# Attention output projection: the handshake semaphores `wo_ready` and `wo_added` start from a count of one, and their waits take one form for every group

A Trainium2 kernel in raw Bass, reviewed for correctness before it was run.

## The reference

~~~python
import numpy as np
import jax
import jax.numpy as jnp
def _softmax(x, axis=-1):
    return jax.nn.softmax(x, axis=axis)
def _gelu(x):
    return jax.nn.gelu(x, approximate=True)
def _silu(x):
    return jax.nn.silu(x)
def _sigmoid(x):
    return jax.nn.sigmoid(x)
def _layernorm(x, axis=-1, eps=1e-05):
    m = jnp.mean(x, axis=axis, keepdims=True)
    v = jnp.var(x, axis=axis, keepdims=True)
    return (x - m) / jnp.sqrt(v + eps)
def _scatter_add(tgt, idx, src, axis=0):
    return tgt.at[idx].add(src)
def _segment_sum(src, seg, n):
    return jax.ops.segment_sum(src, seg, n)
kernel_name = 'mk_xattn_ffn_d2_seqx_r8_e76bcb'
def setup_inputs(seed: int=0):
    np.random.seed(seed)
    _w = jnp.asarray
    def _rec_inputs():
        import jax
        import jax.numpy as jnp
        _rk = jax.random.key(seed)
        x = 0.01048 + 0.1018 * jax.random.normal(jax.random.fold_in(_rk, 1), (4, 256, 256), jnp.float32)
        _lenS = 256 - jax.random.randint(jax.random.fold_in(_rk, 7), (4,), 0, max(1, 256 // 4) + 1, jnp.int32)
        _lenS2 = 256 - jax.random.randint(jax.random.fold_in(_rk, 8), (4,), 0, max(1, 256 // 4) + 1, jnp.int32)
        _ctx_512P = jax.random.normal(jax.random.fold_in(_rk, 11), (4, 16, 64), jnp.float32)
        _ctx_512c = jax.random.dirichlet(jax.random.fold_in(_rk, 511), 0.3 * jnp.ones((16,), jnp.float32), (4, 256))
        _ctx_512t = jnp.einsum('bsk,bkd->bsd', _ctx_512c, _ctx_512P)
        _ctx_512t = _ctx_512t * jax.lax.rsqrt(jnp.mean(jnp.square(_ctx_512t)) + 1e-12) * 0.953939
        ctx_512 = -0.000292821 + 1.00034 * (_ctx_512t + 0.3 * jax.random.normal(jax.random.fold_in(_rk, 611), (4, 256, 64), jnp.float32))
        return (x, ctx_512)
    x, ctx_512 = _rec_inputs()
    def _L0_xattn_setup():
        import jax, jax.numpy as jnp
        import numpy as np
        LRELU_ALPHA = 0.2
        MASK_VAL = -10000000000.0
        B, N, F_IN = (4, 256, 64)
        H, F_OUT = (8, 32)
        F_HID = H * F_OUT
        def gat_layer(x, adj, W, a_self, a_neigh, b):
            feat = jnp.einsum('nf,hfo->hno', x, W)
            attn_self = jnp.einsum('hno,ho->hn', feat, a_self)
            attn_neigh = jnp.einsum('hno,ho->hn', feat, a_neigh)
            e = attn_self[:, :, None] + attn_neigh[:, None, :]
            e = jax.nn.leaky_relu(e, LRELU_ALPHA)
            e = e + MASK_VAL * (1.0 - adj)[None, :, :]
            alpha = jax.nn.softmax(e, axis=-1)
            out = jnp.einsum('hnm,hmo->hno', alpha, feat) + b[:, None, :]
            out = jnp.transpose(out, (1, 0, 2)).reshape(out.shape[1], -1)
            return jax.nn.elu(out)
        key = jax.random.key(seed)
        ks = jax.random.split(key, 10)
        feats = jax.random.normal(ks[0], (B, N, F_IN), dtype=jnp.float32)
        a = (jax.random.uniform(ks[1], (B, N, N)) < 0.01).astype(jnp.float32)
        adj = jnp.maximum(a, jnp.eye(N, dtype=jnp.float32)[None])
        s0 = 1.0 / np.sqrt(F_IN)
        s1 = 1.0 / np.sqrt(F_HID)
        return {'feats': feats, 'adj': adj, 'W0': jax.random.normal(ks[2], (H, F_IN, F_OUT), dtype=jnp.float32) * s0, 'a_self0': jax.random.normal(ks[3], (H, F_OUT), dtype=jnp.float32) * 0.1, 'a_neigh0': jax.random.normal(ks[4], (H, F_OUT), dtype=jnp.float32) * 0.1, 'b0': jnp.zeros((H, F_OUT), dtype=jnp.float32), 'W1': jax.random.normal(ks[5], (H, F_HID, F_OUT), dtype=jnp.float32) * s1, 'a_self1': jax.random.normal(ks[6], (H, F_OUT), dtype=jnp.float32) * 0.1, 'a_neigh1': jax.random.normal(ks[7], (H, F_OUT), dtype=jnp.float32) * 0.1, 'b1': jnp.zeros((H, F_OUT), dtype=jnp.float32)}
    _L0_xattn_all = _L0_xattn_setup()
    _L0_xattn_in = {k: v for k, v in _L0_xattn_all.items() if k in ('W0', 'a_self0', 'a_neigh0', 'b0', 'W1', 'a_self1', 'a_neigh1', 'b1')}
    del _L0_xattn_all
    def _L0_ffn_setup():
        import jax, jax.numpy as jnp
        import numpy as np
        NUM_EXPERTS = 8
        TOP_K = 2
        HIDDEN = 256
        INTER = 512
        GATE_MULT = 0.5
        DOWN_MULT = 0.25
        key = jax.random.key(seed)
        k1, k2, k3, k4, k5 = jax.random.split(key, 5)
        s_h = 1.0 / np.sqrt(HIDDEN)
        s_i = 1.0 / np.sqrt(INTER)
        return {'hidden_states': jax.random.normal(k1, (4, 256, HIDDEN), dtype=jnp.float32), 'w_router': jax.random.normal(k2, (HIDDEN, NUM_EXPERTS), dtype=jnp.float32) * s_h, 'w_gate': jax.random.normal(k3, (NUM_EXPERTS, HIDDEN, INTER), dtype=jnp.float32) * s_h, 'w_up': jax.random.normal(k4, (NUM_EXPERTS, HIDDEN, INTER), dtype=jnp.float32) * s_h, 'w_down': jax.random.normal(k5, (NUM_EXPERTS, INTER, HIDDEN), dtype=jnp.float32) * s_i}
    _L0_ffn_all = _L0_ffn_setup()
    _L0_ffn_in = {k: v for k, v in _L0_ffn_all.items() if k in ('w_router', 'w_gate', 'w_up', 'w_down')}
    del _L0_ffn_all
    def _L1_xattn_setup():
        import jax, jax.numpy as jnp
        import numpy as np
        B, N, D = (16, 256, 64)
        H = 4
        TOP_K_RATIO = 0.3
        key = jax.random.key(seed)
        k1, k2, k3, k4 = jax.random.split(key, 4)
        h = jax.random.normal(k1, (B, N, D), dtype=jnp.float32)
        adj_raw = jax.random.uniform(k2, (B, N, N), dtype=jnp.float32)
        lim = 1.0 / np.sqrt(D)
        Wq = jax.random.uniform(k3, (D, D), minval=-lim, maxval=lim, dtype=jnp.float32)
        Wk = jax.random.uniform(k4, (D, D), minval=-lim, maxval=lim, dtype=jnp.float32)
        gamma_raw = jnp.float32(-0.85)
        return {'h': h, 'adj_raw': adj_raw, 'Wq': Wq, 'Wk': Wk, 'gamma_raw': gamma_raw}
    _L1_xattn_all = _L1_xattn_setup()
    _L1_xattn_in = {k: v for k, v in _L1_xattn_all.items() if k in ('Wq', 'Wk', 'gamma_raw')}
    del _L1_xattn_all
    def _L1_ffn_setup():
        import jax, jax.numpy as jnp
        import numpy as np
        H = 256
        NH = 32
        KVH = 4
        HD = 128
        E = 32
        TOPK = 8
        I = 128
        EPS = 1e-05
        THETA = 10000.0
        def _rmsnorm(x, w, eps=EPS):
            xf = x.astype(jnp.float32)
            var = jnp.mean(xf * xf, axis=-1, keepdims=True)
            return (w * (xf * jax.lax.rsqrt(var + eps))).astype(x.dtype)
        def _rope(x, pos):
            d = x.shape[-1]
            inv_freq = 1.0 / THETA ** (jnp.arange(0, d, 2, dtype=jnp.float32) / d)
            ang = pos.astype(jnp.float32)[:, None] * inv_freq[None, :]
            cos = jnp.cos(ang)[None, :, None, :]
            sin = jnp.sin(ang)[None, :, None, :]
            x1, x2 = jnp.split(x, 2, axis=-1)
            return jnp.concatenate([x1 * cos - x2 * sin, x1 * sin + x2 * cos], axis=-1)
        key = jax.random.key(seed)
        ks = jax.random.split(key, 16)
        s = 0.02
        n = lambda k, shape: jax.random.normal(k, shape, dtype=jnp.float32) * s
        return {'hidden_states': jax.random.normal(ks[0], (1, 64, H), dtype=jnp.float32), 'ln1_w': jnp.ones((H,), jnp.float32), 'ln2_w': jnp.ones((H,), jnp.float32), 'Wq': n(ks[1], (H, NH * HD)), 'Wk': n(ks[2], (H, KVH * HD)), 'Wv': n(ks[3], (H, KVH * HD)), 'Wo': n(ks[4], (NH * HD, H)), 'Wr': n(ks[5], (H, E)), 'expert_bias': jax.random.normal(ks[6], (E,), dtype=jnp.float32) * 0.1, 'Wg': n(ks[7], (E, H, I)), 'Wu': n(ks[8], (E, H, I)), 'Wd': n(ks[9], (E, I, H)), 'Wsg': n(ks[10], (H, I)), 'Wsu': n(ks[11], (H, I)), 'Wsd': n(ks[12], (I, H))}
    _L1_ffn_all = _L1_ffn_setup()
    _L1_ffn_in = {k: v for k, v in _L1_ffn_all.items() if k in ('ln1_w', 'ln2_w', 'Wq', 'Wk', 'Wv', 'Wo', 'Wr', 'expert_bias', 'Wg', 'Wu', 'Wd', 'Wsg', 'Wsu', 'Wsd')}
    del _L1_ffn_all
    return {'x': x, 'ctx_512': ctx_512, 'L0_xattn_W0': _L0_xattn_in['W0'], 'L0_xattn_a_self0': _L0_xattn_in['a_self0'], 'L0_xattn_a_neigh0': _L0_xattn_in['a_neigh0'], 'L0_xattn_b0': _L0_xattn_in['b0'], 'L0_xattn_W1': _L0_xattn_in['W1'], 'L0_xattn_a_self1': _L0_xattn_in['a_self1'], 'L0_xattn_a_neigh1': _L0_xattn_in['a_neigh1'], 'L0_xattn_b1': _L0_xattn_in['b1'], 'L0_ffn_w_router': _L0_ffn_in['w_router'], 'L0_ffn_w_gate': _L0_ffn_in['w_gate'], 'L0_ffn_w_up': _L0_ffn_in['w_up'], 'L0_ffn_w_down': _L0_ffn_in['w_down'], 'L1_xattn_Wq': _L1_xattn_in['Wq'], 'L1_xattn_Wk': _L1_xattn_in['Wk'], 'L1_xattn_gamma_raw': _L1_xattn_in['gamma_raw'], 'L1_ffn_ln1_w': _L1_ffn_in['ln1_w'], 'L1_ffn_ln2_w': _L1_ffn_in['ln2_w'], 'L1_ffn_Wq': _L1_ffn_in['Wq'], 'L1_ffn_Wk': _L1_ffn_in['Wk'], 'L1_ffn_Wv': _L1_ffn_in['Wv'], 'L1_ffn_Wo': _L1_ffn_in['Wo'], 'L1_ffn_Wr': _L1_ffn_in['Wr'], 'L1_ffn_expert_bias': _L1_ffn_in['expert_bias'], 'L1_ffn_Wg': _L1_ffn_in['Wg'], 'L1_ffn_Wu': _L1_ffn_in['Wu'], 'L1_ffn_Wd': _L1_ffn_in['Wd'], 'L1_ffn_Wsg': _L1_ffn_in['Wsg'], 'L1_ffn_Wsu': _L1_ffn_in['Wsu'], 'L1_ffn_Wsd': _L1_ffn_in['Wsd']}
def reference(x, ctx_512, L0_xattn_W0, L0_xattn_a_self0, L0_xattn_a_neigh0, L0_xattn_b0, L0_xattn_W1, L0_xattn_a_self1, L0_xattn_a_neigh1, L0_xattn_b1, L0_ffn_w_router, L0_ffn_w_gate, L0_ffn_w_up, L0_ffn_w_down, L1_xattn_Wq, L1_xattn_Wk, L1_xattn_gamma_raw, L1_ffn_ln1_w, L1_ffn_ln2_w, L1_ffn_Wq, L1_ffn_Wk, L1_ffn_Wv, L1_ffn_Wo, L1_ffn_Wr, L1_ffn_expert_bias, L1_ffn_Wg, L1_ffn_Wu, L1_ffn_Wd, L1_ffn_Wsg, L1_ffn_Wsu, L1_ffn_Wsd):
    import jax
    import jax.numpy as jnp
    def _L0_xattn_ref(feats, adj, W0, a_self0, a_neigh0, b0, W1, a_self1, a_neigh1, b1):
        import jax, jax.numpy as jnp
        import numpy as np
        LRELU_ALPHA = 0.2
        MASK_VAL = -10000000000.0
        B, N, F_IN = (4, 256, 64)
        H, F_OUT = (8, 32)
        F_HID = H * F_OUT
        def gat_layer(x, adj, W, a_self, a_neigh, b):
            feat = jnp.einsum('nf,hfo->hno', x, W)
            attn_self = jnp.einsum('hno,ho->hn', feat, a_self)
            attn_neigh = jnp.einsum('hno,ho->hn', feat, a_neigh)
            e = attn_self[:, :, None] + attn_neigh[:, None, :]
            e = jax.nn.leaky_relu(e, LRELU_ALPHA)
            e = e + MASK_VAL * (1.0 - adj)[None, :, :]
            alpha = jax.nn.softmax(e, axis=-1)
            out = jnp.einsum('hnm,hmo->hno', alpha, feat) + b[:, None, :]
            out = jnp.transpose(out, (1, 0, 2)).reshape(out.shape[1], -1)
            return jax.nn.elu(out)
        def per_graph(x, a):
            h = gat_layer(x, a, W0, a_self0, a_neigh0, b0)
            return gat_layer(h, a, W1, a_self1, a_neigh1, b1)
        return jax.vmap(per_graph)(feats, adj)
    def _L0_ffn_ref(hidden_states, w_router, w_gate, w_up, w_down):
        import jax, jax.numpy as jnp
        import numpy as np
        NUM_EXPERTS = 8
        TOP_K = 2
        HIDDEN = 256
        INTER = 512
        GATE_MULT = 0.5
        DOWN_MULT = 0.25
        orig_shape = hidden_states.shape
        x = hidden_states.reshape(-1, orig_shape[-1])
        router_logits = x @ w_router
        probs = jax.nn.softmax(router_logits, axis=-1)
        top_vals, top_idx = jax.lax.top_k(probs, TOP_K)
        out = jnp.zeros_like(x)
        for e in range(NUM_EXPERTS):
            w_e = jnp.sum(jnp.where(top_idx == e, top_vals, 0.0), axis=-1)
            g = x @ w_gate[e] * GATE_MULT
            u = x @ w_up[e]
            h = jax.nn.silu(g) * u @ w_down[e] * DOWN_MULT
            out = out + w_e[:, None] * h
        return out.reshape(orig_shape)
    def _L1_xattn_ref(h, adj_raw, Wq, Wk, gamma_raw):
        import jax, jax.numpy as jnp
        import numpy as np
        B, N, D = (16, 256, 64)
        H = 4
        TOP_K_RATIO = 0.3
        b, n, dm = h.shape
        d = dm // H
        Q = (h @ Wq.T).reshape(b, n, H, d).transpose(0, 2, 1, 3)
        K = (h @ Wk.T).reshape(b, n, H, d).transpose(0, 2, 1, 3)
        sim = jnp.einsum('bhnd,bhmd->bnm', Q, K) / (jnp.sqrt(jnp.float32(d)) * H)
        k = max(1, int(n * TOP_K_RATIO))
        topk_vals = jax.lax.top_k(sim, k)[0]
        threshold = topk_vals[:, :, -1:]
        sparse_mask = (sim >= threshold).astype(sim.dtype)
        A_learned = jax.nn.sigmoid(sim) * sparse_mask
        A_learned = (A_learned + jnp.swapaxes(A_learned, -1, -2)) * 0.5
        gamma = jax.nn.sigmoid(gamma_raw)
        return (1.0 - gamma) * adj_raw + gamma * A_learned
    def _L1_ffn_ref(hidden_states, ln1_w, ln2_w, Wq, Wk, Wv, Wo, Wr, expert_bias, Wg, Wu, Wd, Wsg, Wsu, Wsd):
        import jax, jax.numpy as jnp
        import numpy as np
        H = 256
        NH = 32
        KVH = 4
        HD = 128
        E = 32
        TOPK = 8
        I = 128
        EPS = 1e-05
        THETA = 10000.0
        def _rmsnorm(x, w, eps=EPS):
            xf = x.astype(jnp.float32)
            var = jnp.mean(xf * xf, axis=-1, keepdims=True)
            return (w * (xf * jax.lax.rsqrt(var + eps))).astype(x.dtype)
        def _rope(x, pos):
            d = x.shape[-1]
            inv_freq = 1.0 / THETA ** (jnp.arange(0, d, 2, dtype=jnp.float32) / d)
            ang = pos.astype(jnp.float32)[:, None] * inv_freq[None, :]
            cos = jnp.cos(ang)[None, :, None, :]
            sin = jnp.sin(ang)[None, :, None, :]
            x1, x2 = jnp.split(x, 2, axis=-1)
            return jnp.concatenate([x1 * cos - x2 * sin, x1 * sin + x2 * cos], axis=-1)
        B, S, _ = hidden_states.shape
        resid = hidden_states
        h = _rmsnorm(hidden_states, ln1_w)
        pos = jnp.arange(S)
        q = (h @ Wq).reshape(B, S, NH, HD)
        k = (h @ Wk).reshape(B, S, KVH, HD)
        v = (h @ Wv).reshape(B, S, KVH, HD)
        q = _rope(q, pos)
        k = _rope(k, pos)
        rep = NH // KVH
        k = jnp.repeat(k, rep, axis=2)
        v = jnp.repeat(v, rep, axis=2)
        scores = jnp.einsum('bqhd,bkhd->bhqk', q, k) / jnp.sqrt(jnp.float32(HD))
        causal = jnp.tril(jnp.ones((S, S), dtype=bool))
        scores = jnp.where(causal[None, None], scores, jnp.float32(-1000000000.0))
        attn = jax.nn.softmax(scores, axis=-1)
        o = jnp.einsum('bhqk,bkhd->bqhd', attn, v).reshape(B, S, NH * HD) @ Wo
        x = resid + o
        resid = x
        h = _rmsnorm(x, ln2_w)
        t = h.reshape(-1, H)
        T = t.shape[0]
        router_scores = jax.nn.sigmoid(t @ Wr)
        _, idx = jax.lax.top_k(router_scores + expert_bias[None, :], TOPK)
        w = jnp.take_along_axis(router_scores, idx, axis=1)
        w = w / jnp.sum(w, axis=-1, keepdims=True)
        wfull = jnp.zeros((T, E), jnp.float32).at[jnp.arange(T)[:, None], idx].set(w)
        g = jnp.einsum('th,ehi->tei', t, Wg)
        u = jnp.einsum('th,ehi->tei', t, Wu)
        act = jax.nn.silu(g) * u
        moe = jnp.einsum('tei,te,eih->th', act, wfull, Wd)
        shared = jax.nn.silu(t @ Wsg) * (t @ Wsu) @ Wsd
        return resid + (moe + shared).reshape(B, S, H)
    x = x + _L0_xattn_ref(ctx_512, _layernorm(x, axis=-1), L0_xattn_W0, L0_xattn_a_self0, L0_xattn_a_neigh0, L0_xattn_b0, L0_xattn_W1, L0_xattn_a_self1, L0_xattn_a_neigh1, L0_xattn_b1)
    x = x + _L0_ffn_ref(_layernorm(x, axis=-1), L0_ffn_w_router, L0_ffn_w_gate, L0_ffn_w_up, L0_ffn_w_down)
    x = x + _L1_xattn_ref(ctx_512, _layernorm(x, axis=-1), L1_xattn_Wq, L1_xattn_Wk, L1_xattn_gamma_raw)
    x = x + _L1_ffn_ref(_layernorm(x, axis=-1), L1_ffn_ln1_w, L1_ffn_ln2_w, L1_ffn_Wq, L1_ffn_Wk, L1_ffn_Wv, L1_ffn_Wo, L1_ffn_Wr, L1_ffn_expert_bias, L1_ffn_Wg, L1_ffn_Wu, L1_ffn_Wd, L1_ffn_Wsg, L1_ffn_Wsu, L1_ffn_Wsd)
    return x
_drawn_inputs = setup_inputs
def setup_inputs(seed=0):
    import zlib
    import numpy as np
    out = dict(_drawn_inputs(seed))
    spreads = {'L0_xattn_b0': (0.0, 0.1),
     'L0_xattn_b1': (0.0, 0.1),
     'L1_ffn_ln1_w': (1.0, 0.6),
     'L1_ffn_ln2_w': (1.0, 0.6)}
    factors = {'L1_ffn_Wq': 8.0,
     'L1_ffn_Wk': 8.0,
     'L1_ffn_Wr': 8.0,
     'L1_ffn_expert_bias': 8.0,
     'L1_ffn_Wg': 8.0,
     'L1_ffn_Wu': 8.0,
     'L1_ffn_Wd': 8.0,
     'L1_ffn_Wsg': 8.0,
     'L1_ffn_Wsu': 8.0,
     'L1_ffn_Wsd': 8.0}
    for name, (base, spread) in spreads.items():
        noise = np.random.default_rng([zlib.crc32(name.encode()), seed]).standard_normal(out[name].shape)
        drawn = base * np.exp(spread * noise) if base else spread * noise
        out[name] = jnp.asarray(drawn.astype(out[name].dtype))
    for name, factor in factors.items():
        out[name] = (out[name] * factor).astype(out[name].dtype)
    return out
~~~

## The kernel before

This version passed the check below.

Parts that the change does not touch are left out, as marked.

~~~python
from contextlib import ExitStack
import numpy as np
import concourse.bass as bass
from concourse import mybir
P = 128
B, N, D = 4, 256, 256
T = B * N // P
NT = N // P
HC = D // P
FC = 64
GH, GO = 8, 32
E0, I0, K0 = 8, 512, 2
E1, I1, K1 = 32, 128, 8
TOPK = int(N * 0.3)
NH, KV, HD = 32, 4, 128
REP = NH // KV
EPS = 1e-5
MASK = 1e10
NEG = 0.2
ROW = 32
TR = ROW + 8
QUAD = 4
F32 = mybir.dt.float32
F32R = mybir.dt.float32r
ALU = mybir.AluOpType
ACT = mybir.ActivationFunctionType
X = mybir.AxisListType.X
# ... lines 28 to 53 left out
def build(nc, x, ctxT, W0, W1, a_self0, a_neigh0, a_self1, a_neigh1, b01,
          w_router, w_gate, w_up, w_down, WqT, WkT, gamma, ln1, ln2, Wq, Wk, Wv, Wo, Wr, ebias,
          Wg, Wu, Wd, ident_in, ind_in, rope_q, rope_k, causal_in, out):
    with ExitStack() as ctx:
        def sb(name, shape, dt=F32):
            return ctx.enter_context(nc.sbuf_tensor(name, shape, dt))
        def sem(name):
            return ctx.enter_context(nc.semaphore(name))
        bank = [ctx.enter_context(nc.psum_tensor(f"bank{i}", [P, 512], F32)) for i in range(8)]
# ... lines 63 to 96 left out
        gate_w = incoming.enter_context(nc.sbuf_tensor("gate_w", [P, 2, HC, I0], F32))
        up_w = incoming.enter_context(nc.sbuf_tensor("up_w", [P, 2, HC, I0], F32))
        down_w = incoming.enter_context(nc.sbuf_tensor("down_w", [P, 2, I0 // P, D], F32))
# ... lines 100 to 105 left out
        def sb_resting(name, shape):
            return resting.enter_context(nc.sbuf_tensor(name, shape, F32))
# ... lines 108 to 115 left out
        def sb_early(name, shape, dt=F32):
            return early.enter_context(nc.sbuf_tensor(name, shape, dt))
# ... lines 118 to 150 left out
        def sb_parts(name, shape):
            return parts.enter_context(nc.sbuf_tensor(name, shape, F32R))
# ... lines 153 to 172 left out
        S = {n: sem(n) for n in (
# ... lines 174 to 190 left out
            "s_ready", "s_shift", "p_exp", "p_inv", "p_norm", "pT_ready", "pT_copied",
            "o_ready", "o_high", "o_copied", "wo_ready", "wo_added",
            "out_done")}
        expert_in = {0: (S["exp_in0"], S["exp_in1"]), 1: (S["moe_in0"], S["moe_in1"])}
# ... lines 195 to 202 left out
        ROUNDS = 4
        UNITS = GH
        QUADS = GH // QUAD
        TURNS = B // 2
        ALL = ROUNDS * UNITS
        ALLQ = ROUNDS * QUADS
        LAST = ALL + 8
        def prep_at(k):
            return {-1: 0, UNITS - 2: 1, 2 * UNITS - 1: 2, 3 * UNITS - 1: 3}.get(k)
        def quad_at(k, lag):
            j = (k - lag - 8) // QUAD
            return j if (k - lag - 8) % QUAD == 0 and 0 <= j < ALLQ else None
        def alphaT_copied(i, k):
            return S["alphaT_dve" if k % 2 else "alphaT_act"], i * (ALL // 2) + (k // 2 + 1)
        Q_BANK, S_BANK, PT_BANK, O_BANK = bank[0:2], bank[2:4], bank[4:6], bank[6:8]
        LN_POOL = (T - 3, T - 2, T - 1)
        AU = REP * B
        PROJ = 2 * (REP + 1)
        def half_at(k, lag):
            h, half = divmod(k - lag, B)
            return (h + 2, (half,)) if 0 <= h < REP - 1 and half < 2 else None
        block = ctx.enter_context(nc.Block())
        @block.sync
        def _(sp):
# ... lines 227 to 246 left out
            with sp.Fori(0, TURNS) as i:
# ... lines 248 to 250 left out
                sp.wait_ge(S["feat_ready"], i * ROUNDS * NT + 2 * NT)
                sp.sem_inc(S["sp_held"])
            def load_expert(which, e, par):
                m = mix[which]
                g, u, d = m["src"]
                I = m["IC"] * P
# ... lines 257 to 261 left out
            def load_experts(which):
# ... lines 263 to 266 left out
                with sp.Fori(0, pairs) as i:
                    for par in range(2):
                        e = i * 2 + (2 + par)
                        sp.wait_ge(m["wlo"], e * 3 - 3)
                        sp.sem_inc(S["sp_held"])
                        load_expert(which, e, par)
                for e in range(2 + 2 * pairs, m["E"]):
# ... lines 274 to 284 left out
            def load_output(g):
                sp.dma_start(wo_g[:], Wo.rearrange("(g r p) n -> g p r n", g=KV, p=P)[
                    bass.ds(g, 1)].rearrange("g p r n -> p (g r) n")).then_inc(S["wo_in"], 16)
            with sp.Fori(0, KV - 1) as g:
                sp.wait_ge(S["wqk_lo"], 2 * g + 2)
                sp.sem_inc(S["sp_held"])
                load_output(g)
                sp.wait_ge(S["wo_lo"], g + 1)
                sp.wait_ge(S["v_ready"], 2 * g + 2)
                sp.sem_inc(S["sp_held"])
                load_projections(g + 1)
            sp.wait_ge(S["wqk_lo"], 2 * KV)
            load_output(KV - 1)
            sp.wait_ge(S["q_sin"], KV * PROJ)
            sp.wait_ge(S["q_ready"], KV * PROJ)
            sp.wait_ge(S["v_ready"], KV * 2)
            load_experts(1)
            for half in range(2):
# ... lines 303 to 307 left out
        def _(pe):
# ... lines 309 to 321 left out
            def graph_attention():
                FEAT, MISC, ZB, PTB, OB = bank[0], bank[1], bank[2:4], bank[4:6], bank[6:8]
                pe.wait_ge(S["wa_done"], 1)
                pe.wait_ge(S["sim_copied"], T)
                with pe.Fori(0, TURNS) as i:
# ... lines 327 to 331 left out
                    def prep(r):
                        layer, p = divmod(r, 2)
                        if layer == 0:
                            pe.wait_ge(S[f"ctx_in{p}"], i * 16 + 16)
                        else:
                            pe.wait_ge(S["g_elu"], i * ALLQ + QUADS * (p + 1))
                        if r >= 1:
                            pe.wait_ge(S["st_copied"], i * ROUNDS * 3 + 3 * r)
                        ks, src = sources(r)
                        wat = (lambda c: wat0[:]) if layer == 0 else (lambda c: wat1[:, c, :])
                        was = (lambda c: was0[:]) if layer == 0 else (lambda c: was1[:, c, :])
                        pe.sem_inc(S["pe_held"])
                        for c in range(ks):
                            mm = pe.matmul(MISC[0:TR, 0:N], wat(c), src(c), start=c == 0, stop=c == ks - 1)
# ... lines 346 to 350 left out
                    def features(r, nt):
                        if nt == 0 and r >= 1:
                            pe.wait_ge(S["feat_copied"], i * ROUNDS + r)
                        elif nt == 0:
                            pe.wait_ge(S["x1_added"], i * 4 + 1)
                        ks, src = sources(r)
                        w = (lambda c: w0[:]) if r < 2 else (lambda c: w1[:, c, :])
                        for c in range(ks):
                            mm = pe.matmul(FEAT[:, nt * D:nt * D + D], src(c)[:, nt * P:nt * P + P],
# ... lines 360 to 424 left out
            def turn_norm(which, w=None):
                for t in range(T + 2):
# ... lines 427 to 433 left out
                    if w is not None and t >= 2:
                        E = w.shape[2]
# ... lines 436 to 441 left out
            def mixture(which):
                m = mix[which]
                IC, steps = m["IC"], 2 * m["E"]
                GB, UB, DB = bank[0:2], bank[2:4], bank[4:8]
                def gate_up(s, mod):
                    half, par = mod % 2, mod // 2
                    if half == 0:
                        pe.wait_ge(m["wlo"], 3 * (s // 2) + 3 if isinstance(s, int) else (s // 2) * 3 + 3)
                    for ic in range(IC):
                        q = s * IC + ic
                        if not isinstance(s, int) or q >= 2:
                            pe.wait_ge(m["hid"], q - 1)
                        qp = (mod * IC + ic) % 2
# ... lines 455 to 461 left out
                def down(s, mod):
                    pe.wait_ge(m["hid"], s * IC + IC)
                    if not isinstance(s, int) or s >= 2:
                        pe.wait_ge(m["acc"], s * 2 - 2)
                    for j in range(4):
# ... lines 467 to 473 left out
                def body(s, mod):
                    if not isinstance(s, int) or s + 1 < steps:
                        gate_up(s + 1, (mod + 1) % 4)
                    down(s, mod)
# ... lines 478 to 491 left out
            def attention():
# ... lines 493 to 506 left out
                def values(g):
                    pe.wait_ge(S["wkv_in"], g * 32 + 32)
                    pe.sem_inc(S["pe_held"])
                    for half in range(2):
                        for j in range(4):
                            t = 4 * half + j
                            for c in range(HC):
                                mm = pe.matmul(S_BANK[half][:, j * HD:j * HD + HD], actT[:, c, t * P:t * P + P],
                                               wv_g[:, c, :], start=c == 0, stop=c == HC - 1)
                        mm.then_inc(S["v_ready"], 1)
                def group(g, last):
                    def scores(k):
                        h, b = divmod(k, B)
                        if b % 2 == 0:
                            pe.wait_ge(S["q_rot"], g * PROJ + (2 * (h + 1) + b // 2 + 1))
                        if k < 2:
                            pe.wait_ge(S["v_copied"], g * 2 + (k + 1))
                        if k >= 2:
                            pe.wait_ge(S["s_shift"], g * AU + (k - 1))
                        for nt in range(NT):
                            mm = pe.matmul(S_BANK[k % 2][:, nt * P:nt * P + (nt + 1) * P],
                                           qT[:, h % 2, b * N + nt * P:b * N + nt * P + P],
                                           kT[:, b * N:b * N + (nt + 1) * P], start=True, stop=True)
                        mm.then_inc(S["s_ready"], 1)
                    def turn(k):
                        pe.wait_ge(S["p_norm"], g * AU + (k + 1))
                        if k >= 2:
                            pe.wait_ge(S["pT_copied"], g * AU + (k - 1))
                        elif not isinstance(g, int):
                            pe.wait_ge(S["wo_added"], g * (T // 2))
                        for j in range(3):
                            mm = pe.transpose(PT_BANK[k % 2][:, j * P:j * P + P], prob[:, k % 4, j * P:j * P + P], ident[:])
                        mm.then_inc(S["pT_ready"], 1)
                    def weigh(k):
                        b = k % B
                        pe.wait_ge(S["pT_copied"], g * AU + (k + 1))
                        if k >= 2:
                            pe.wait_ge(S["o_copied"], g * AU + (k - 1))
                        pe.matmul(O_BANK[k % 2][:, 0:N], vt[:, b * NT, :], probT[:, k % 2, 0:N],
                                  start=True, stop=False)
                        pe.matmul(O_BANK[k % 2][:, P:N], vt[:, b * NT + 1, :], probT[:, k % 2, N:N + P],
                                  start=False, stop=True).then_inc(S["o_ready"], 1)
                    def project_out(pairs):
                        for j in pairs:
                            if j >= 2:
                                pe.wait_ge(S["wo_added"], g * (T // 2) + (j - 1))
                            for u in range(2):
                                t = 2 * j + u
                                for h in range(REP):
                                    mm = split_product(
                                        pe, PT_BANK[j % 2][:, u * D:u * D + D],
                                        [oT[r][h][:, t * P:t * P + P] for r in range(2)],
                                        [wo_r[:, r, h, :] for r in range(2)], h == 0, h == REP - 1)
                            mm.then_inc(S["wo_ready"], 1)
                    for k in range(AU + 3):
                        if k == 0:
                            scores(0)
                        if k + 1 < AU:
                            scores(k + 1)
                        if (q := half_at(k, 0)) is not None:
                            project(g, *q)
                        if k == AU and not last:
                            keys(g + 1)
                        if 0 <= k - 2 < AU:
                            turn(k - 2)
                        if 0 <= k - 3 < AU:
                            weigh(k - 3)
                    if not last:
                        values(g + 1)
                    pe.wait_ge(S["o_copied"], g * AU + AU)
                    pe.wait_ge(S["wo_lo"], g + 1)
                    project_out((0, 1))
                    if not last:
                        project(g + 1, 1)
                    project_out((2, 3))
                values(0)
                pe.wait_ge(S["actT_lo"], 4)
                keys(0)
                project(0, 1)
                with pe.Fori(0, KV - 1) as g:
                    group(g, False)
                group(KV - 1, True)
            similarity()
            pe.wait_ge(S["const_in"], 16 * 6)
            graph_attention()
            turn_norm(0, wr0)
            mixture(0)
            symmetric()
            turn_norm(1)
            attention()
            turn_norm(2, wr1)
            mixture(1)
        @block.scalar
        def _(act):
            chain = Chain(act, S["act_chain"])
            def roots(src, scale):
                act.activation(sd[:], src, ACT.Sqrt, bias=eps[:, 0:1], scale=scale).then_inc(S["sd_done"], 1)
            def graph_attention():
                FEAT, ZB, PTB = bank[0], bank[2:4], bank[4:6]
                with act.Fori(0, TURNS) as i:
                    def copy_features(r):
# ... lines 608 to 656 left out
            def high_parts(which, e, par):
                m = mix[which]
                IC = m["IC"]
                act.wait_ge(expert_in[which][par], e * 24 + (48 - 24 * par))
                if not isinstance(e, int) or e >= 2:
                    act.wait_ge(m["down"], e * 4 - 4)
                I = IC * P
                for w, r in ((gate_w[:, par, :, 0:I], gate_r[:, par, 0, :, 0:I]),
                             (up_w[:, par, :, 0:I], up_r[:, par, 0, :, 0:I]),
                             (down_w[:, par, 0:IC, :], down_r[:, par, 0, 0:IC, :])):
                    act.activation(r, w, ACT.Copy).then_inc(m["whi"], 1)
            def mixture(which):
                m = mix[which]
                IC = m["IC"]
                last = 2 * m["E"] - 2
                def body(s, mod):
                    for ic in range(IC):
                        q = s * IC + ic
                        qp = (mod * IC + ic) % 2
                        act.wait_ge(m["gu"], q + 1)
                        if not isinstance(s, int) or q >= 2:
                            act.wait_ge(m["hid"], q - 1)
                        act.activation(silu[:, qp, :], bank[qp][:], ACT.Silu, scale=m["scale"]
                                       ).then_inc(m["silu"], 1)
                    if mod % 2 == 0 and (not isinstance(s, int) or s < last):
                        high_parts(which, s // 2 + 1, (mod // 2 + 1) % 2)
                expert_steps(act, 2 * m["E"], body)
            def squares():
                for t in range(T):
                    act.wait_ge(S["wo_added"], (KV - 1) * (T // 2) + t // 2 + 1)
                    chain.link(act.activation(sq[:], xs[:, t, :], ACT.Square, accum_out=mv[:, t, 0:1]))
                roots(mv[:, :, 0], 1.0 / D)
            def scaled_copy(which, w):
                for t in range(T):
                    act.wait_ge(S["normT_ready"], which * T + t + 1)
                    for c in range(HC):
                        ins = act.activation(actT[:, c, t * P:t * P + P], bank[t % 2][:, c * P:c * P + P],
                                             ACT.Copy, scale=lnw[:, w, c:c + 1])
                    ins.then_inc(S["normT_copied"], 1)
            def high_weights(g):
                act.wait_ge(S["wkv_in"], g * 32 + 32)
                act.wait_ge(S["wq_in"], g * 16 + 16)
                if not isinstance(g, int):
                    act.wait_ge(S["q_ready"], g * PROJ)
                act.activation(wqk_r[:, 0, :, 0:HD], wk_g[:], ACT.Copy).then_inc(S["wqk_hi"], 1)
                act.activation(wqk_r[:, 0, :, HD:], wq_g[:], ACT.Copy).then_inc(S["wqk_hi"], 1)
            def attention():
                act.wait_ge(S["att_in"], 48)
                def swap_halves(g, n, halves=(0, 1)):
                    for half in halves:
                        act.wait_ge(S["q_ready"], g * PROJ + (2 * n + half + 1))
                        if n:
                            act.wait_ge(S["q_sin"], g * PROJ + (2 * n + half - 1))
                        act.activation(swap[0:64, half, :], Q_BANK[half][64:P, :], ACT.Copy)
                        act.activation(swap[64:P, half, :], Q_BANK[half][0:64, :], ACT.Copy).then_inc(S["q_swapped"], 1)
                def high_outputs(g):
                    act.wait_ge(S["wo_in"], g * 16 + 16)
                    if not isinstance(g, int):
                        act.wait_ge(S["wo_ready"], g * (T // 2))
                    act.activation(wo_r[:, 0], wo_g[:], ACT.Copy).then_inc(S["wo_hi"], 1)
                def group(g, last):
                    def exps(k):
                        act.wait_ge(S["s_shift"], g * AU + (k + 1))
                        for nt in range(NT):
                            ins = act.activation(prob[:, k % 4, nt * P:nt * P + (nt + 1) * P],
                                                 prob[:, k % 4, nt * P:nt * P + (nt + 1) * P], ACT.Exp,
                                                 bias=pmin[:, k % 4, nt:nt + 1], scale=-1.0,
                                                 accum_out=psum_[:, k % 4, nt:nt + 1])
                        ins.then_inc(S["p_exp"], 1)
                    def copy_T(k):
                        act.wait_ge(S["pT_ready"], g * AU + (k + 1))
                        if k >= 2:
                            act.wait_ge(S["o_ready"], g * AU + (k - 1))
                        act.activation(probT[:, k % 2, :], PT_BANK[k % 2][:, 0:3 * P], ACT.Copy).then_inc(S["pT_copied"], 1)
                    def high_out(k):
                        h, b = divmod(k, B)
                        act.wait_ge(S["o_ready"], g * AU + (k + 1))
                        act.activation(oT[0][h][:, b * N:b * N + N], O_BANK[k % 2][:, 0:N], ACT.Copy
                                       ).then_inc(S["o_high"], 1)
                    for k in range(AU + 4):
                        if 0 <= k - 4 < AU:
                            high_out(k - 4)
                        if (q := half_at(k, 1)) is not None:
                            swap_halves(g, *q)
# ... lines 741 to 752 left out
                swap_halves(0, 1)
                with act.Fori(0, KV - 1) as g:
                    group(g, False)
                group(KV - 1, True)
            act.wait_ge(S["sim_in"], 64)
            act.wait_ge(S["zero_done"], 1)
# ... lines 759 to 795 left out
        def _(pool):
            chain = Chain(pool, S["pool_chain"])
            def signal(ins, name, count):
                ins.then_inc(S[name], 1)
                pool.wait_ge(S[name], count)
                pool.sem_inc(S["pool_held"])
            pool.wait_ge(S["gat_in"], 16 * 8)
            with pool.Fori(0, TURNS) as i:
                chain.restart()
                for p in range(2):
                    pool.wait_ge(S["adj_ready"], i * 2 + (p + 1))
                    pool.sem_inc(S["pool_held"])
                    both = adj[:, p].rearrange("p u n -> p (u n)")
                    chain.link(pool.tensor_scalar(both, both, -1.0, 1.0, ALU.mult, ALU.add))
                    signal(pool.tensor_scalar(both, both, MASK, 0.0, ALU.mult, ALU.add),
                           "adj_bias", i * 2 + (p + 1))
            def low_parts(which):
                m = mix[which]
                I = m["IC"] * P
# ... lines 815 to 837 left out
            def group_work(g):
                for n in range(REP + 1):
                    if n == 4:
                        pool.wait_ge(S["wo_hi"], g + 1)
                        signal(pool.tensor_tensor(wo_r[:, 1], wo_g[:], wo_r[:, 0].bitcast(F32), ALU.subtract),
                               "wo_lo", g + 1)
                    tab = rk if n == 0 else rq
                    for half in range(2):
                        pool.wait_ge(S["q_swapped"], g * PROJ + (2 * n + half + 1))
# ... lines 847 to 853 left out
            low_weights(0)
            with pool.Fori(0, KV - 1) as g:
                group_work(g)
                low_weights(g + 1)
            group_work(KV - 1)
            low_parts(1)
        @block.vector
        def _(dve):
# ... lines 862 to 865 left out
                chain.link(dve.engine_nop())
                for t in range(T):
                    ins = dve.bn_aggr(mv[:, t, :], stats[:, t, :])
                ins.then_inc(S["rstd_done"], 1)
            def inverses(n):
                dve.wait_ge(S["sd_done"], n + 1)
                chain.link(dve.reciprocal(rstd[:], sd[:]))
            def layer_norm_tile(dst, t, src=xs):
                return dve.tensor_scalar(dst, src[:, t, :], mv[:, t, 0:1], rstd[:, t:t + 1], ALU.subtract, ALU.mult)
            def prepare_vectors():
                dve.wait_ge(S["gat_in"], 16 * 8)
                chain.link(dve.memset(wat0[:], 0.0))
                chain.link(dve.memset(wat1[:], 0.0))
                heads = lambda ap: ap.rearrange("p (h o) -> p h o", h=GH)
                for j, (wa_0, wa_1) in enumerate(((was0, was1), (wat0, wat1))):
                    chain.link(dve.tensor_tensor(wa_tmp[0:FC, j, :], w0[:], avec[0:FC, j, :], ALU.mult))
                    chain.link(dve.tensor_reduce(wa_0[:, 0:GH], heads(wa_tmp[0:FC, j, :]), X, ALU.add))
                    for c in range(HC):
                        chain.link(dve.tensor_tensor(wa_tmp[:, 2 + 2 * c + j, :], w1[:, c, :], avec[:, 2 + j, :], ALU.mult))
                        chain.link(dve.tensor_reduce(wa_1[:, c, 0:GH], heads(wa_tmp[:, 2 + 2 * c + j, :]), X, ALU.add))
                chain.link(dve.tensor_copy(wat0[:, ROW:], wat0[:, 0:GH]))
                chain.link(dve.tensor_copy(wat1[:, :, ROW:], wat1[:, :, 0:GH]))
                dve.tensor_scalar(bT1[:], bT[:], -1.0, None, ALU.add)
                dve.tensor_copy(ind[:], ind_f[:]).then_inc(S["wa_done"], 1)
                dve.sem_inc(S["x1_added"])
            def graph_attention():
                FEAT, MISC, PTB, OB = bank[0], bank[1], bank[4:6], bank[6:8]
                with dve.Fori(0, TURNS) as i:
                    chain.restart()
                    def prep(r):
                        layer, p = divmod(r, 2)
                        if layer == 0:
                            for nt in range(NT):
                                t = i * 4 + (2 * p + nt)
                                ins = dve.tensor_scalar(
                                    adj[:, p, nt, :], xs[:, bass.ds(t, 1), :].rearrange("p u c -> p (u c)"),
                                    mv[:, bass.ds(t, 1), 0:1].rearrange("p u c -> p (u c)"), rstd[:, bass.ds(t, 1)],
                                    ALU.subtract, ALU.mult)
                            ins.then_inc(S["adj_ready"], 1)
                        dve.wait_ge(S["st_ready"], i * ROUNDS + (r + 1))
                        dve.tensor_copy(t_parts[:, p, :], MISC[0:TR, 0:N]).then_inc(S["st_copied"], 1)
                        dve.tensor_scalar(neg_s[:, p].rearrange("p u h -> p (u h)"), MISC[:, N:N + NT * GH], -1.0, None,
                                          ALU.mult).then_inc(S["st_copied"], 1)
                        dve.wait_ge(S["st_copied"], i * ROUNDS * 3 + (3 * r + 1))
                        dve.tensor_tensor(t_parts[ROW:, p, :], MISC[ROW:TR, 0:N], t_parts[ROW:, p, :].bitcast(F32),
                                          ALU.subtract).then_inc(S["st_copied"], 1)
                    def edges(k):
                        r, h = divmod(k, UNITS)
                        dve.wait_ge(S["z_negated"], i * ALL + (k + 1))
                        if h == 0 and r < 2:
                            dve.wait_ge(S["adj_bias"], i * 2 + (r + 1))
# ... lines 917 to 948 left out
                    def elu(j):
                        r, c = divmod(j, QUADS)
                        dve.wait_ge(S["g_exps"], i * ALLQ + (j + 1))
                        dve.wait_ge(S["g_max"], i * ALLQ + (j + 1))
                        dst = h1T if r < 2 else x1T
                        dve.scalar_tensor_tensor(dst[:, r % 2, c, :], g_exp[:, j % 2, :], 1.0, g_pos[:, j % 2, :],
                                                 ALU.min, ALU.add).then_inc(S["g_elu"], 1)
# ... lines 956 to 977 left out
            def router0():
                R = lambda j: route[:, j, :, 0:E0]
# ... lines 980 to 1015 left out
            def keep_top(e, part):
                row = (lambda a: a[:, e, :]) if isinstance(e, int) else \
                    (lambda a: a[:, bass.ds(e, 1), :].rearrange("p u c -> p (u c)"))
                parts, rounds = 2 * I0 // P, TOPK // 8
                if part == 0:
                    chain.restart()
                    chain.link(dve.tensor_copy(work[:], row(sim)))
                for r in range(part, rounds if part == parts - 1 else part + 1):
                    chain.link(dve.max(top8[:], work[:]))
                    chain.link(dve.match_replace(work[:], top8[:], work[:], -3.0e38))
# ... lines 1026 to 1038 left out
            def mixture(which):
                m = mix[which]
                IC, wt = m["IC"], m["wt"]
                DB = bank[4:8]
                def multiply(s, mod):
                    if not isinstance(s, int) or s >= 2:
                        dve.wait_ge(m["down"], s * 2 - 2)
                    for ic in range(IC):
# ... lines 1047 to 1056 left out
                        if which == 0:
                            keep_top(s // 2 if isinstance(s, int) else (s - mod % 2) // 2, mod % 2 * IC + ic)
                def add(s, mod):
                    e = s // 2 if isinstance(s, int) else None
                    for j in range(4):
                        t = 4 * (mod % 2) + j
# ... lines 1063 to 1066 left out
                        if e is not None:
                            w = wt[:, e, t:t + 1]
                        else:
                            w = wt[:, bass.ds((s - (mod % 2)) // 2, 1), t:t + 1].rearrange("p e t -> p (e t)")
                        ins = dve.scalar_tensor_tensor(xs[:, t, :], DB[2 * (mod % 2) + j // 2][:, j % 2 * D:j % 2 * D + D],
# ... lines 1072 to 1078 left out
                def body(s, mod):
                    if not isinstance(s, int) or s + 1 < steps:
                        multiply(s + 1, (mod + 1) % 4)
                    add(s, mod)
                expert_steps(dve, steps, body)
            def normalised(which, subtract, src=xs):
                for t in range(T):
                    if which * T + t >= 2:
                        dve.wait_ge(S["normT_ready"], which * T + t - 1)
                    if subtract:
                        ins = layer_norm_tile(norm[:, t % 2, :], t, src)
                    else:
                        ins = dve.tensor_scalar(norm[:, t % 2, :], xs[:, t, :], rstd[:, t:t + 1], None, ALU.mult)
                    ins.then_inc(S["norm_done"], 1)
# ... lines 1093 to 1126 left out
            def attention():
                dve.wait_ge(S["att_in"], 48)
                def cosines(g, n, halves=(0, 1)):
                    tab = rk if n == 0 else rq
                    for half in halves:
                        dve.wait_ge(S["q_swapped"], g * PROJ + (2 * n + half + 1))
# ... lines 1133 to 1137 left out
                def rotate(g, n, halves=(0, 1)):
                    for half in halves:
                        dve.wait_ge(S["q_cos"], g * PROJ + (2 * n + half + 1))
                        dve.wait_ge(S["q_sin"], g * PROJ + (2 * n + half + 1))
                        dst = kT[:, half * 512:half * 512 + 512] if n == 0 else \
                            qT[:, (n - 1) % 2, half * 512:half * 512 + 512]
                        dve.tensor_tensor(dst, rot_c[:, half], rot_s[:, half], ALU.add).then_inc(S["q_rot"], 1)
# ... lines 1145 to 1149 left out
                def group(g, last):
                    def shift(k):
                        dve.wait_ge(S["s_ready"], g * AU + (k + 1))
                        if k >= 4:
                            dve.wait_ge(S["pT_ready"], g * AU + (k - 3))
                        dve.sem_inc(S["dve_held"])
                        for nt in range(NT):
                            ins = dve.tensor_tensor_reduce(
                                out=prob[:, k % 4, nt * P:nt * P + (nt + 1) * P],
                                in0=S_BANK[k % 2][:, nt * P:nt * P + (nt + 1) * P],
                                in1=causal[:, P - nt * P:2 * P], scale=1.0, scalar=3.0e38, op0=ALU.add, op1=ALU.min,
                                accum_out=pmin[:, k % 4, nt:nt + 1])
                        ins.then_inc(S["s_shift"], 1)
                    def normalise(k):
                        dve.wait_ge(S["p_exp"], g * AU + (k + 1))
                        dve.reciprocal(pinv[:, k % 4, :], psum_[:, k % 4, :]).then_inc(S["p_inv"], 1)
                        dve.wait_ge(S["p_inv"], g * AU + (k + 1))
                        for nt in range(NT):
                            ins = dve.tensor_scalar(prob[:, k % 4, nt * P:nt * P + (nt + 1) * P],
                                                    prob[:, k % 4, nt * P:nt * P + (nt + 1) * P],
                                                    pinv[:, k % 4, nt:nt + 1], None, ALU.mult)
                        ins.then_inc(S["p_norm"], 1)
                    def low_out(k):
                        h, b = divmod(k, B)
                        dve.wait_ge(S["o_high"], g * AU + (k + 1))
                        dve.tensor_tensor(oT[1][h][:, b * N:b * N + N], O_BANK[k % 2][:, 0:N],
                                          oT[0][h][:, b * N:b * N + N].bitcast(F32), ALU.subtract
                                          ).then_inc(S["o_copied"], 1)
                    def add_out(j):
                        dve.wait_ge(S["wo_ready"], g * (T // 2) + (j + 1))
                        rows = xs[:, 2 * j:2 * j + 2, :]
                        dve.tensor_tensor(rows, PT_BANK[j % 2].rearrange("p (t c) -> p t c", t=2), rows,
                                          ALU.add).then_inc(S["wo_added"], 1)
                    for k in range(AU + 4):
                        if (q := half_at(k, 3)) is not None:
                            rotate(g, *q)
                        if (q := half_at(k, 2)) is not None:
                            cosines(g, *q)
                        if k < AU:
                            shift(k)
                        if 0 <= k - 1 < AU:
                            normalise(k - 1)
                        if 0 <= k - 4 < AU:
                            low_out(k - 4)
                    if not last:
                        cosines(g + 1, 0)
                        copy_values(g + 1)
                        rotate(g + 1, 0)
                    add_out(0)
                    add_out(1)
                    if not last:
                        cosines(g + 1, 1)
                        rotate(g + 1, 1)
                    add_out(2)
                    add_out(3)
# ... lines 1205 to 1209 left out
                rotate(0, 1)
                with dve.Fori(0, KV - 1) as g:
                    group(g, False)
                group(KV - 1, True)
            dve.memset(eps[:], EPS).then_inc(S["zero_done"], 1)
            prepare_vectors()
            dve.wait_ge(S["x_in"], 16)
            statistics(xs)
            inverses(0)
            graph_attention()
            statistics(xs)
            inverses(1)
            normalised(0, True)
            split_activations(0)
            router0()
            dve.wait_ge(S["sig_done"], T)
            mixture(0)
            dve.wait_ge(S["acc0"], 4 * E0)
            statistics(xs)
            third()
            dve.wait_ge(S["x3_done"], T)
            statistics(x3)
            inverses(3)
            chain.link(dve.tensor_tensor(ymean[:], mv[:, :, 1], rstd[:], ALU.mult))
            dve.tensor_tensor(ymean[:], ymean[:], rstd[:], ALU.mult).then_inc(S["var_scaled"], 1)
            chain.link(dve.tensor_copy(rstd3[:], rstd[:]))
            inverses(4)
            chain.link(dve.tensor_tensor(rstd[:], rstd[:], rstd3[:], ALU.mult))
            normalised(1, True, x3)
            for t in range(T):
                dve.tensor_scalar(xs[:, t, :], x3[:, t, :], mv[:, t, 0:1], rstd3[:, t:t + 1], ALU.subtract, ALU.mult)
            attention()
            inverses(5)
            dve.wait_ge(S["wo_added"], KV * (T // 2))
            normalised(2, False)
            split_activations(2)
            dve.wait_ge(S["rexp_done"], 2)
            dve.engine_nop().then_inc(S["rmax_done"], 1)
            router1()
            mixture(1)
def kernel(**inputs):
    import concourse.bacc as bacc
    from concourse.bass_utils import run_bass_kernel_spmd
    a = {k: np.asarray(v) for k, v in inputs.items()}
    flat = lambda name: a[name].reshape(-1)
    heads_last = lambda w: np.transpose(w, (1, 0, 2)).reshape(w.shape[1], -1)
    pos = np.arange(N, dtype=np.float32)
    inv = (1.0 / 10000.0 ** (np.arange(0, HD, 2, dtype=np.float32) / HD)).astype(np.float32)
    ang = (pos[:, None] * inv[None, :]).astype(np.float32).T
    cos, sin = np.cos(ang), np.sin(ang)
    rope_k = np.stack([np.concatenate([cos, cos]), np.concatenate([-sin, sin])], 1).astype(np.float32)
    rope_q = (rope_k * np.float32(-1.0 / np.sqrt(HD))).astype(np.float32)
    causal = np.zeros((P, 2 * P), np.float32)
    causal[:, P:] = np.triu(np.full((P, P), 1e9, np.float32), 1)
    ind = np.zeros((TR, GH, P), np.float32)
    for h in range(GH):
        ind[[h, ROW + h], h] = 1.0
    arrays = dict(
        x=a["x"], ctxT=np.transpose(a["ctx_512"], (2, 0, 1)),
# ... lines 1269 to 1283 left out
    for name, v in arrays.items():
        v = np.ascontiguousarray(v)
        feeds[f"in_{name}"] = v
        args[name] = nc.dram_tensor(f"in_{name}", v.shape, mybir.dt.from_np(v.dtype), kind="ExternalInput").ap()
    args["out"] = nc.dram_tensor("out_0", (B, N, D), F32, kind="ExternalOutput").ap()
# ... lines 1289 to 1292 left out
~~~

## The change

The output-projection handshake of the last attention block uses two counters. `wo_ready` says that PE has finished a pair of token tiles in PSUM, and `wo_added` says that DVE has added the pair into the residual. The change gives each counter a starting increment and raises every threshold by one, so that the first group waits on a real count of one. The branches on `isinstance(g, int)` can then go, and the rolled groups and the peeled last group carry the same explicit waits for reuse of `PT_BANK` and `wo_r`.

~~~diff
--- before.py
+++ after.py
@@ -531,10 +531,10 @@
                     def turn(k):
                         pe.wait_ge(S["p_norm"], g * AU + (k + 1))
                         if k >= 2:
                             pe.wait_ge(S["pT_copied"], g * AU + (k - 1))
-                        elif not isinstance(g, int):
-                            pe.wait_ge(S["wo_added"], g * (T // 2))
+                        else:
+                            pe.wait_ge(S["wo_added"], g * (T // 2) + 1)
                         for j in range(3):
                             mm = pe.transpose(PT_BANK[k % 2][:, j * P:j * P + P], prob[:, k % 4, j * P:j * P + P], ident[:])
                         mm.then_inc(S["pT_ready"], 1)
                     def weigh(k):
@@ -548,9 +548,9 @@
                                   start=False, stop=True).then_inc(S["o_ready"], 1)
                     def project_out(pairs):
                         for j in pairs:
                             if j >= 2:
-                                pe.wait_ge(S["wo_added"], g * (T // 2) + (j - 1))
+                                pe.wait_ge(S["wo_added"], g * (T // 2) + j)
                             for u in range(2):
                                 t = 2 * j + u
                                 for h in range(REP):
                                     mm = split_product(
@@ -578,8 +578,9 @@
                     project_out((0, 1))
                     if not last:
                         project(g + 1, 1)
                     project_out((2, 3))
+                pe.sem_inc(S["wo_ready"])
                 values(0)
                 pe.wait_ge(S["actT_lo"], 4)
                 keys(0)
                 project(0, 1)
@@ -682,9 +683,9 @@
                         high_parts(which, s // 2 + 1, (mod // 2 + 1) % 2)
                 expert_steps(act, 2 * m["E"], body)
             def squares():
                 for t in range(T):
-                    act.wait_ge(S["wo_added"], (KV - 1) * (T // 2) + t // 2 + 1)
+                    act.wait_ge(S["wo_added"], (KV - 1) * (T // 2) + t // 2 + 2)
                     chain.link(act.activation(sq[:], xs[:, t, :], ACT.Square, accum_out=mv[:, t, 0:1]))
                 roots(mv[:, :, 0], 1.0 / D)
             def scaled_copy(which, w):
                 for t in range(T):
@@ -710,10 +711,9 @@
                         act.activation(swap[0:64, half, :], Q_BANK[half][64:P, :], ACT.Copy)
                         act.activation(swap[64:P, half, :], Q_BANK[half][0:64, :], ACT.Copy).then_inc(S["q_swapped"], 1)
                 def high_outputs(g):
                     act.wait_ge(S["wo_in"], g * 16 + 16)
-                    if not isinstance(g, int):
-                        act.wait_ge(S["wo_ready"], g * (T // 2))
+                    act.wait_ge(S["wo_ready"], g * (T // 2) + 1)
                     act.activation(wo_r[:, 0], wo_g[:], ACT.Copy).then_inc(S["wo_hi"], 1)
                 def group(g, last):
                     def exps(k):
                         act.wait_ge(S["s_shift"], g * AU + (k + 1))
@@ -887,8 +887,9 @@
                 chain.link(dve.tensor_copy(wat1[:, :, ROW:], wat1[:, :, 0:GH]))
                 dve.tensor_scalar(bT1[:], bT[:], -1.0, None, ALU.add)
                 dve.tensor_copy(ind[:], ind_f[:]).then_inc(S["wa_done"], 1)
                 dve.sem_inc(S["x1_added"])
+                dve.sem_inc(S["wo_added"])
             def graph_attention():
                 FEAT, MISC, PTB, OB = bank[0], bank[1], bank[4:6], bank[6:8]
                 with dve.Fori(0, TURNS) as i:
                     chain.restart()
@@ -1175,9 +1176,9 @@
                         dve.tensor_tensor(oT[1][h][:, b * N:b * N + N], O_BANK[k % 2][:, 0:N],
                                           oT[0][h][:, b * N:b * N + N].bitcast(F32), ALU.subtract
                                           ).then_inc(S["o_copied"], 1)
                     def add_out(j):
-                        dve.wait_ge(S["wo_ready"], g * (T // 2) + (j + 1))
+                        dve.wait_ge(S["wo_ready"], g * (T // 2) + (j + 2))
                         rows = xs[:, 2 * j:2 * j + 2, :]
                         dve.tensor_tensor(rows, PT_BANK[j % 2].rearrange("p (t c) -> p t c", t=2), rows,
                                           ALU.add).then_inc(S["wo_added"], 1)
                     for k in range(AU + 4):
@@ -1239,9 +1240,9 @@
             for t in range(T):
                 dve.tensor_scalar(xs[:, t, :], x3[:, t, :], mv[:, t, 0:1], rstd3[:, t:t + 1], ALU.subtract, ALU.mult)
             attention()
             inverses(5)
-            dve.wait_ge(S["wo_added"], KV * (T // 2))
+            dve.wait_ge(S["wo_added"], KV * (T // 2) + 1)
             normalised(2, False)
             split_activations(2)
             dve.wait_ge(S["rexp_done"], 2)
             dve.engine_nop().then_inc(S["rmax_done"], 1)
~~~

## The check

The check is the build for the chip, then a run in the instruction-level simulator with its race detector on. The run must end, and the outputs must be finite and agree with the reference within bounds. The ways it can end:

A. it passes
B. a data race: two accesses to the same memory (SBUF, PSUM or DRAM) that nothing orders, a PSUM bank conflict among them
C. a semaphore race: a wait that different increments can meet, or an increment or clear that is not ordered with a wait and can change what the wait sees
D. deadlock or hang: instructions wait on each other for ever, whether the build finds the cycle, the simulator stops, or the run times out
E. NaN or inf turns up in an output or on the way
F. wrong values: finite, but they differ from the reference by more than the check allows
G. a read of memory that was never written or still holds another tile's data, or an access out of bounds
H. the build refuses the kernel: no space, an operand or instruction that the hardware rules do not allow, or a check of the builder such as low-precision accumulation
I. the chip stops the program with an error

## The review, before the run

The change touches no data instruction. The risk lies in counts, in the origin of the two seeds, and in the waits that are new for the peeled group. T = 8, so T//2 = 4. KV = 4 makes three rolled groups (g = 0..2) and one peeled group (g = 3).

**Seeds.** `dve.sem_inc(S["wo_added"])` stands at the end of `prepare_vectors`, which DVE calls once, outside any loop. `pe.sem_inc(S["wo_ready"])` stands in the body of PE's `attention()`, before `values(0)` and outside the `Fori`, and also runs once. In the visible code every later increment of a counter comes from the same engine as its seed: `wo_added` from `add_out` on DVE, `wo_ready` from `project_out` on PE. The seed is therefore always the first increment. `x1_added` already has such a DVE seed and a PE wait of `i * 4 + 1`.

**Counts.** After g whole groups each counter holds 1 + 4g.
- `add_out(j)` needs pair j of group g, so 1 + 4g + (j + 1). The code has `g * 4 + (j + 2)`. It matches.
- `project_out` for j ≥ 2 reuses bank `j % 2` and needs `add_out(j - 2)`, so 1 + 4g + (j - 1) = 4g + j. It matches.
- `turn(0)` and `turn(1)` need all adds of the previous group, so 4g + 1: 1, 5, 9 and 13. It matches.
- `high_outputs(g)` overwrites `wo_r[:, 0]` and needs all products of the previous group, so 4g + 1. It matches.
- `squares` reads `xs[:, t, :]` after pair t//2 of group 3: 1 + 12 + t//2 + 1 = 14 + t//2, against `12 + t // 2 + 2`. The last value is 17.
- The final DVE wait is 17, which equals 1 + 16 increments.

No wait is one too low, which would expose a bank or `xs`. None is one too high.

**New waits and deadlock.**
- For g = 0, `turn` waits for 1, which DVE gave at the start of the kernel.
- `high_outputs(0)` waits for 1, which PE gives on entering `attention()`. PE gets there after `turn_norm(1)`, which needs ACT's `scaled_copy`. `high_outputs` is local to ACT's `attention()`, so it should follow those copies. Its call site is in omitted lines.
- For g = 3, `turn(0)` now waits for 13. DVE reaches 13 in `add_out(3)` of group 2, before it runs any `shift` or `normalise` of group 3. The `p_norm` wait just above already implied that, so no cycle is added.
- `high_outputs(3)` waits for `wo_ready` 13. The rolled groups 1 and 2 made the equivalent wait (4 and 8 unseeded), so the same schedule resolves it.

**Banks.** `PT_BANK` goes from `project_out` (PE) to `add_out` (DVE), then to `turn` (PE) and `copy_T` (ACT). Both PE reuse points keep their edge, and the last group now states it directly. For k ≥ 2 `turn` still waits on `pT_copied`.

**`wo_r`.** ACT writes the high half after PE's last read. Pool writes the low half after `wo_hi`, and PE reads after `wo_lo`. The order is unchanged.

**Sequencer increments.** The Trainium skill's PSUM page warns that an increment on a sequencer-only instruction does not signal completion of earlier engine work. No data hangs on the seeds, since they only mark that no earlier group exists. The first matmul or add increment is dispatched afterwards and cannot overtake them.

**Form of the waits.** Two waits before one transpose or activation already occur in these functions, and register expressions such as `g * 4 + 1` occur elsewhere. No semaphore is added, and nothing visible clears these two.

**Numerics, shapes, dtypes and initialisation** are untouched.

The least trusted place is the omitted code. A wait there on `wo_ready` or `wo_added` with an old threshold would now pass one pair early. Every visible use was raised consistently, and the visible SP and Pool code uses `wo_in`, `wo_hi` and `wo_lo` instead.

Chances: A 93%, B 2%, C 2%, D 1.5%, E 0.3%, F 0.5%, G 0.2%, H 0.3%, I 0.2%.

Forecast: A

## The result

The version passed the check.

## Which parts matter

Each of these was run through the same check:

- the change without its part at lines 535 to 536 (from `elif not isinstance(g, int):`) of the kernel before: passed the check
- the change without its part at lines 582 to 686 (from `values(0)`) of the kernel before: deadlocked ("DeadlockException: Deadlock detected! / simulate(): machine quiescent with 10 timeline(s) still parked — deadlock: /   core 0 I-172: parked on SemWait { wait: SyncWait { sync_type: semaphore, id: 188, ant_name: Some("wo_lo"), wait_mode: sem_ge_reg, wait_value: None, wait_reg: Some("SP_tmp_168") }, receive_overhead_ns: 0 }")
- the change without its part at lines 1179 to 1243 (from `dve.wait_ge(S["wo_ready"], g * (T // 2) + (j + 1))`) of the kernel before: failed with a data race ("PsumBankConflict: PSUM bank conflict (core 0): DVE READ(bank4) and the earlier PE WRITE(bank4) both use PSUM bank 4, partitions 0-31, and nothing orders them: the earlier instruction is PE instruction #2567 and engine DVE is only synchronized with PE instructions through #2544. Two engines may not access one 2048-byte PSUM bank within the same 32-partition quadrant at the same time, reads included and whether or not their bytes overlap (here partitions 0-127 on PE and 0-127 on DVE): the bank is one single-ported RAM per partition and the hardware does no")

## Why

The change holds because the seed and every visible threshold on each counter rose by one together. T // 2 is 4, so after g whole groups both counters hold 4g + 1.

**The adds.** PE writes a pair into `PT_BANK[j % 2]` and DVE reads it. The only order visible in the printed code is `dve.wait_ge(S["wo_ready"], g * (T // 2) + (j + 2))`. Pair j finishes at 4g + 1 + (j + 1), which is that value.

With this part left out, the threshold was 4g + j + 1 while the seed stayed. `add_out(0)` of group 0 then waited for 1, which the seed alone supplies. The run reported "DVE READ(bank4) and the earlier PE WRITE(bank4)", and bank 4 is `PT_BANK[0]`. That part also lowered the final DVE wait to 16, so the run does not test that wait alone.

**The PE seed.** In PE's `group`, `pe.wait_ge(S["wo_lo"], g + 1)` stands before `project_out`, whose products carry the real `wo_ready` increments. In Pool's `group_work`, `pool.wait_ge(S["wo_hi"], g + 1)` stands before the `wo_lo` signal. In ACT's `high_outputs`, the `wo_ready` wait stands before the `wo_hi` increment.

Without the seed, ACT waits for `wo_ready` 1, which PE can give only after `wo_lo` 1. Pool gives that only after `wo_hi` 1, which ACT holds. The run without the seed deadlocked. The printed timeline is parked on `wo_lo` with register `SP_tmp_168`, which fits SP's own `sp.wait_ge(S["wo_lo"], g + 1)`. SP is a bystander in that ring. Since `wo_lo` never reaches 1, it is stuck on the first trip.

The same part held the new threshold in `squares`, 14 + t // 2. The old 13 + t // 2 would let ACT read `xs[:, t, :]` one add early. The deadlock came first, so that value was not run alone.

**Reuse of `PT_BANK` by `turn`.** This threshold is not load-bearing. With the old lines kept, rolled groups waited for 4g, one add early, and group 3 had no `wo_added` wait here; the run passed.

At 4g the adds through pair 2 of the previous group are done, which frees bank 4 for `turn(0)`. Bank 5, last read by `add_out(3)`, and in group 3 bank 4 as well, are covered by `pe.wait_ge(S["p_norm"], g * AU + (k + 1))`. DVE runs `normalise` of group g after all adds of group g - 1.

**Reuse inside `project_out`.** Pair j needs `add_out(j - 2)`, at 4g + j, as written. At the old 4g + j - 1, PE could write pair 2 into bank 4 while `add_out(0)` still reads it. This was not run.

**The DVE seed.** `turn(0)` of group 0 waits for `wo_added` 1, and the first add needs products that PE issues later in its code. Without the seed PE should stop there for ever. This was not run.

**`wo_r`.** `high_outputs(g)` waits for 4g + 1, after all products of the previous group. In the earlier version a call with an integer `g` had no such wait, and that version passed. If the last group's call takes its integer `g`, some other order covers that group. The call site lies in lines left out, so which order it is stays open, as does whether the rolled groups need the wait.

## On a chip

The Trainium skill's PSUM page says that an increment on a sequencer-only instruction does not signal completion of earlier engine work. By the code the two seeds guard no data, so this leaves no visible risk for them. No chip run is shown, and timing there is open.

## The review in hindsight

The forecast was right. The deciding step was to write each counter as 1 + 4g and check every visible wait against it: `add_out`, `project_out`, `turn`, `high_outputs`, `squares` and the final wait at 17. The two failing runs show that this was the right test. An `add_out` threshold one too low gave a bank conflict, and a missing PE seed gave a deadlock.

One statement was too broad: "No wait is one too low, which would expose a bank or `xs`." For `turn`, a value one too low passed. The review had the reason in hand, since it said of group 3 that "The `p_norm` wait just above already implied that". It used this only to rule out a cycle. Applied to the rolled groups, it would have marked the `turn` wait as redundant and left `add_out`, `project_out` and `squares` among the places to weigh.

The review also did not spell out the ring through `wo_lo`, `wo_hi` and `wo_ready` that makes the PE seed necessary. For that wait it checked that the seed comes early enough, not what happens without it.

## What to carry to other kernels

When a semaphore gets a starting increment, write its value after each trip as a formula and compare every wait on every engine with it. A consumer's wait left at the old value can be met by the seed alone, and a raised wait without its seed can close a ring through several engines. Ask for each wait whether another one already implies it, because a threshold set too low in a redundant wait can pass the check and proves nothing about the others.
